# A change to a kernel

A Trainium2 kernel in Tile. Each change is traced through the code before it is run; then its result is given, and at the end why.

## The inputs

The reference program's inputs, by name, type and shape:

~~~text
L0_attn_X: float32 [4, 512, 512]
L0_attn_ln_w: float32 [512]
L0_attn_ln_b: float32 [512]
L0_attn_W_in: float32 [512, 1536]
L0_attn_W_out: float32 [512, 512]
L0_ffn_gate_w: float32 [512, 64]
L0_ffn_bias: float32 [64]
L0_ffn_w_gate: float32 [64, 512, 192]
L0_ffn_w_up: float32 [64, 512, 192]
L0_ffn_w_down: float32 [64, 192, 512]
L0_ffn_ws_gate: float32 [512, 192]
L0_ffn_ws_up: float32 [512, 192]
L0_ffn_ws_down: float32 [192, 512]
~~~

## The kernel

This version passes the check below. Parts that the changes do not touch are left out, as marked.

~~~python
import math
from contextlib import ExitStack
import concourse.bass as bass
import concourse.tile as tile
from concourse import mybir
from concourse.masks import make_identity
from concourse._compat import with_exitstack
F32 = mybir.dt.float32
BF = mybir.dt.bfloat16
U32 = mybir.dt.uint32
AF = mybir.ActivationFunctionType
ALU = mybir.AluOpType
AX = mybir.AxisListType
P = 128
B, S, D = 4, 512, 512
T = B * S
NT = T // P
TPB = S // P
DC = D // P
H, DH = 16, 32
HG = P // DH
NC = H // HG
ROT = DH // 2
E, K, F = 64, 6, 192
G, KG = 8, 4
EG = E // G
FH = F // 2
CAP = 96
NEG = -3.0e38
# ... lines 30 to 53 stand in the diff
    nc = tc.nc
    X = X.flatten_outer_dims()
    out = out.flatten_outer_dims()
    const = ctx.enter_context(tc.tile_pool(name="const", bufs=1))
    small = ctx.enter_context(tc.tile_pool(name="small", bufs=4))
    xp = ctx.enter_context(tc.tile_pool(name="xp", bufs=3))
    wp = ctx.enter_context(tc.tile_pool(name="wp", bufs=WS))
    dram = ctx.enter_context(tc.tile_pool(name="dram", bufs=1, space=bass.MemoryType.DRAM))
    gw = const.tile([P, DC, E], F32, name="gw")
    nc.scalar.dma_start(gw, gate_w.rearrange("(p c) e -> p c e", c=DC))
    bias_b = const.tile([P, E], F32, name="bias_b")
    nc.scalar.dma_start(bias_b, bias.partition_broadcast(P))
# ... lines 66 to 70 left out
    lnw_b = const.tile([P, D], F32, name="lnw_b")
    lnb_b = const.tile([P, D], F32, name="lnb_b")
# ... lines 73 to 77 left out
    before = const.tile([P, P], BF, name="before")
    nc.gpsimd.affine_select(out=before, in_=ones, compare_op=ALU.is_gt, fill=0.0, base=0,
                            pattern=[[1, P]], channel_multiplier=-1)
    ones8 = const.tile([P, G, G], F32, name="ones8")
    nc.gpsimd.memset(ones8, 1.0)
    lower = const.tile([P, G, G], F32, name="lower")
    nc.gpsimd.affine_select(out=lower, in_=ones8, compare_op=ALU.is_gt, fill=0.0, base=0,
                            pattern=[[1, G], [-1, G]], channel_multiplier=0)
    iota_e = const.tile([P, E], F32, name="iota_e")
    nc.gpsimd.iota(iota_e, pattern=[[1, E]], base=0, channel_multiplier=0,
                   allow_small_or_imprecise_dtypes=True)
    iota_1 = const.tile([P, E], F32, name="iota_1")
    nc.gpsimd.iota(iota_1, pattern=[[1, E]], base=1, channel_multiplier=0,
                   allow_small_or_imprecise_dtypes=True)
# ... lines 92 to 97 stand in the diff
        n = len(rows)
        st = small.tile([P, n, 6], F32, tag="st", name="st")
        mv = small.tile([P, n, 2], F32, tag="mv", name="mv")
        for i, r in enumerate(rows):
            nc.vector.bn_stats(st[:, i, :], r)
            nc.vector.bn_aggr(mv[:, i, :], st[:, i, :])
        v = small.tile([P, n], F32, tag="v", name="v")
        nc.vector.tensor_scalar(v, mv[:, :, 1], EPS, None, ALU.add)
        sd = small.tile([P, n], F32, tag="sd", name="sd")
        nc.scalar.activation(sd, v, AF.Sqrt)
        r0 = small.tile([P, n], F32, tag="r0", name="r0")
        nc.vector.reciprocal(r0, sd)
        c = small.tile([P, n], F32, tag="c", name="c")
        nc.vector.tensor_mul(c, v, r0)
        nc.vector.tensor_mul(c, c, r0)
        nc.vector.tensor_scalar(c, c, -0.5, 1.5, ALU.mult, ALU.add)
        rs = small.tile([P, n], F32, tag="rs", name="rs")
        nc.vector.tensor_mul(rs, r0, c)
        return mv, rs
    def normalize(dst, src, mv, rs, i):
        nc.vector.tensor_scalar(dst, src, mv[:, i, 0:1], rs[:, i:i + 1], ALU.subtract, ALU.mult)
    def transposed(dst, src, n, w, rows, pool, copy):
        ps = pool.tile([P, 512], F32, tag="ps", name="ps_t")
        view = ps[:w, :n * rows].rearrange("p (c r) -> p c r", c=n)
        for c in range(n):
            nc.tensor.transpose(view[:, c, :], src[:, c * w:(c + 1) * w], ident[:rows, :rows])
        copy(dst, view)
    BY_SIGMOID, BY_TANH = ("sigmoid", 0.5), ("tanh", 0.25)
    def gate_up(bT, weights, rows, psum, pool, silu=BY_SIGMOID):
        gu = psum.tile([P, 512], F32, tag="ps", name="gu")
        for c in range(DC):
            nc.tensor.matmul(gu[:rows, :2 * F].rearrange("p (w f) -> p w f", w=2),
                             lhsT=bT[:, c, :], rhs=weights[:, :, c, :], start=c == 0, stop=c == DC - 1)
        sg = pool.tile([P, F], F32, tag="sg", name="sg")
        h = pool.tile([P, F], F32, tag="h", name="h")
        if silu is BY_SIGMOID:
            nc.scalar.activation(sg[:rows], gu[:rows, 0:F], AF.Sigmoid)
            nc.vector.tensor_mul(sg[:rows], sg[:rows], gu[:rows, 0:F])
        else:
            nc.scalar.activation(sg[:rows], gu[:rows, 0:F], AF.Tanh, scale=0.5)
# ... lines 138 to 158 stand in the diff
    def load_expert(layer, e, extra):
        slot = (extra if e % (WS + WX) >= WS else wp).tile([P, 2560], F32, tag="w", name="w")
        wgu = slot[:, 0:2 * DC * F].rearrange("p (w c f) -> p w c f", w=2, c=DC)
        wd = slot[:FH, 2 * DC * F:].rearrange("p (c d) -> p c d", c=2)
        nc.sync.dma_start(wgu[:, 0], w_gate[e].rearrange("(p c) f -> p c f", c=DC))
        nc.sync.dma_start(wgu[:, 1], w_up[e].rearrange("(p c) f -> p c f", c=DC))
        nc.sync.dma_start(wd, w_down[e].rearrange("(c p) d -> p c d", p=FH))
        loaded[layer, e] = (wgu, wd)
    class Route:
        def __init__(self, layer, rp, psT, psM, xt_bufs, silu):
            self.layer, self.rp, self.psT, self.psM, self.xt_bufs, self.silu = layer, rp, psT, psM, xt_bufs, silu
            self.before_g = rp.tile([P, E], BF, name="before_g", bufs=1)
            nc.vector.memset(self.before_g, 0.0)
# ... lines 172 to 184 stand in the diff
            self.xT[g, i] = xT
        def score(self, g, i):
            lg = self.psM.tile([P, 512], F32, tag="ps", name="lg")
            for c in range(DC):
                nc.tensor.matmul(lg[:, :E], lhsT=self.xT[g, i][:, c, :], rhs=gw[:, c, :],
                                 start=c == 0, stop=c == DC - 1)
            nc.scalar.copy(self.lgs[g][:, i, :], lg[:, :E])
            if i == TPB - 1:
                scores = self.rp.tile([P, TPB, E], F32, tag="scores", name="scores")
                nc.scalar.activation(scores, self.lgs[g], AF.Sigmoid)
# ... lines 195 to 206 stand in the diff
                nc.vector.tensor_tensor(mt[:, :, 0:w], m1[:, :, 0:w], m1[:, :, w:2 * w], ALU.min)
                nc.vector.tensor_tensor(m1[:, :, 0:w], m1[:, :, 0:w], m1[:, :, w:2 * w], ALU.max)
                nc.vector.tensor_tensor(m2[:, :, 0:w], m2[:, :, 0:w], m2[:, :, w:2 * w], ALU.max)
                nc.vector.tensor_tensor(m2[:, :, 0:w], m2[:, :, 0:w], mt[:, :, 0:w], ALU.max)
            grp = rp.tile([P, TPB, G], F32, tag="grp", name="grp")
# ... lines 212 to 219 stand in the diff
            nc.vector.tensor_tensor(
                eqv, eqv, lower.rearrange("p g j -> p (g j)").unsqueeze(1).to_broadcast([P, TPB, G * G]),
                ALU.mult)
            nc.vector.tensor_add(gt, gt, eq)
            rank = rp.tile([P, TPB, G], F32, tag="rank", name="rank")
            nc.vector.tensor_reduce(rank, gt, AX.X, ALU.add)
            inn = rp.tile([P, TPB * G], F32, tag="inn", name="inn")
            off = rp.tile([P, TPB * G], F32, tag="off", name="off")
            rankf = rank.rearrange("p t g -> p (t g)")
            nc.vector.tensor_scalar(inn, rankf, float(KG), None, ALU.is_lt)
            nc.vector.tensor_scalar(off, rankf, float(KG), NEG, ALU.is_ge, ALU.mult)
            nc.vector.tensor_tensor(gs, gs, inn.unsqueeze(2).to_broadcast([P, TPB * G, EG]), ALU.mult)
            nc.vector.tensor_tensor(gs, gs, off.unsqueeze(2).to_broadcast([P, TPB * G, EG]), ALU.add)
            top = rp.tile([P, TPB, 8], F32, tag="top", name="top")
            topi = rp.tile([P, TPB, 8], U32, tag="topi", name="topi")
            for i in range(TPB):
                nc.vector.max(top[:, i, :], sb[:, i, :])
# ... lines 237 to 243 stand in the diff
            ohk = oh.rearrange("p (k t) e -> p k (t e)", k=K)
            half = K // 2
            nc.vector.tensor_add(ohk[:, 0:half], ohk[:, 0:half], ohk[:, half:K])
            M = rp.tile([P, TPB, E], BF, tag="M", name="M", bufs=2)
            Mf = M.rearrange("p t e -> p (t e)")
            nc.vector.tensor_add(Mf, ohk[:, 0], ohk[:, 1])
            nc.vector.tensor_add(Mf, Mf, ohk[:, 2])
            Ms = rp.tile([P, TPB, E], BF, tag="Ms", name="Ms", bufs=2)
            nc.vector.tensor_copy(Ms[:, 0, :], self.before_g)
            for i in range(1, TPB):
                nc.vector.tensor_add(Ms[:, i, :], Ms[:, i - 1, :], M[:, i - 1, :])
# ... lines 255 to 261 stand in the diff
            nc.vector.reciprocal(den, den)
            nc.vector.tensor_scalar(den, den, W_SCALE, None, ALU.mult)
            nc.vector.tensor_tensor(wt, wt, den.unsqueeze(2).to_broadcast([P, TPB, E]), ALU.mult)
            nc.sync.dma_start(xn_d[self.layer][g * S:(g + 1) * S, D:XW].rearrange("(t p) e -> p t e", p=P), wt)
        def send(self, g):
            rp, M, Ms = self.rp, self.M.pop(g), self.Ms.pop(g)
            pp = self.psM.tile([P, 512], F32, tag="ps", name="pp")
            n = TPB * E
# ... lines 270 to 278 stand in the diff
            ts = rp.tile([P, TPB, 8], F32, tag="top", name="ts")
# ... lines 280 to 294 stand in the diff
                    sent[self.layer].append(ins)
        def gate(self, g, i):
            self.h[g, i] = gate_up(self.xT.pop((g, i)), wsgu, P, self.psM, self.rp, self.silu)
        def turn_h(self, g, i):
            hT = self.rp.tile([FH, 2, P], F32, tag="hT", name="hT")
            transposed(hT, self.h.pop((g, i)), 2, FH, P, self.psT, nc.scalar.copy)
            self.hT[g, i] = hT
        def down(self, g, xs, i):
            t = g * TPB + i
            so = self.psM.tile([P, 512], F32, tag="ps", name="so")
            hT = self.hT.pop((g, i))
            for c in range(2):
                nc.tensor.matmul(so, lhsT=hT[:, c, :], rhs=wsd[:, c, :], start=c == 0, stop=c == 1)
            nc.vector.scalar_tensor_tensor(xs[i], so, self.silu[1], xs[i], ALU.mult, ALU.add)
            nc.sync.dma_start(total[self.layer][0][t * P:(t + 1) * P, :], xs[i])
    def experts(layer, extra, psA, psB, psD):
# ... lines 311 to 317 stand in the diff
            def load_rows(e):
                xr = ep.tile([CAP, XW], F32, tag="xr", name="xr", bufs=GA + 3)
                nc.gpsimd.indirect_dma_start(
                    out=xr, out_offset=None, in_=xn_d[layer],
                    in_offset=bass.IndirectOffsetOnAxis(ap=en[:, e, 0:1].bitcast(U32), axis=0))
                rows[e] = xr
            bTs, hs = {}, {}
            def turn(e):
                bTs[e] = ep.tile([P, DC, CAP], F32, tag="bT", name="bT")
                transposed(bTs[e], rows[e], DC, P, CAP, psA, nc.vector.tensor_copy)
            def turn_h(e):
                hT = ep.tile([FH, 2, CAP], F32, tag="hT", name="hT")
                transposed(hT, hs.pop(e)[:CAP], 2, FH, CAP, psB, nc.scalar.copy)
                return hT
            def down(e, hT):
                wd = loaded.pop((layer, e))[1]
                eo = psD.tile([P, 512], F32, tag="ps", name="eo")
                for c in range(2):
                    nc.tensor.matmul(eo[:CAP], lhsT=hT[:, c, :], rhs=wd[:, c, :],
                                     start=c == 0, stop=c == 1)
                ob = ep.tile([CAP, D], F32, tag="ob", name="ob", bufs=4)
                nc.scalar.activation(ob, eo[:CAP], AF.Copy, scale=rows.pop(e)[:, D + e:D + e + 1])
                nc.gpsimd.indirect_dma_start(
                    out=total[layer][e % 2], in_=ob, in_offset=None,
                    out_offset=bass.IndirectOffsetOnAxis(ap=en[:, e, 0:1].bitcast(U32), axis=0),
                    compute_op=ALU.add)
# ... lines 344 to 346 left out
            for e in range(E + 1):
# ... lines 348 to 351 left out
                if e > 0:
                    hT = turn_h(e - 1)
                if e < E:
                    hs[e] = gate_up(bTs.pop(e), loaded[layer, e][0], CAP, psD, ep)
                if e > 0:
                    down(e - 1, hT)
                    if e + WS + WX - 1 < E:
                        load_expert(layer, e + WS + WX - 1, extra)
    ctx.enter_context(tc.manual_schedule(engines={mybir.EngineType.PE}))
    with ExitStack() as s:
        extra = s.enter_context(tc.tile_pool(name="wx0", bufs=WX))
        psA = s.enter_context(tc.tile_pool(name="psA", bufs=2, space=bass.MemoryType.PSUM))
        psB = s.enter_context(tc.tile_pool(name="psB", bufs=2, space=bass.MemoryType.PSUM))
# ... lines 365 to 371 stand in the diff
                x = (rp if g == B - 1 else xp).tile([P, D], F32, tag=f"x{i}", name=f"x{i}", bufs=1 if g == B - 1 else 3)
                nc.sync.dma_start(x, X[t * P:(t + 1) * P, :])
# ... lines 374 to 407 stand in the diff
        slot = wp.tile([P, 2560], F32, tag="w", name="w")
        win.append(slot[:, 0:DC * D].rearrange("p (c f) -> p c f", c=DC))
        src = W_out if n == 3 else W_in[:, n * D:(n + 1) * D]
        nc.sync.dma_start(win[n], src.rearrange("(c p) f -> p c f", p=P))
    nc.scalar.dma_start(rope_sb, rope.rearrange("(i p) c -> p i c", p=P))
    nc.scalar.dma_start(lnw_b, ln_w.partition_broadcast(P))
    nc.scalar.dma_start(lnb_b, ln_b.partition_broadcast(P))
    with ExitStack() as s:
        qp = s.enter_context(tc.tile_pool(name="qp", bufs=2))
        ap = s.enter_context(tc.tile_pool(name="ap", bufs=2))
# ... lines 418 to 426 stand in the diff
        nc.gpsimd.memset(pick, 0.0)
        for j in range(HG):
            nc.gpsimd.affine_select(out=pick[j * DH:j * DH + DH], in_=pick1[j * DH:j * DH + DH],
                                    compare_op=ALU.is_equal, fill=0.0, base=0,
                                    pattern=[[-1, NC], [0, P]], channel_multiplier=1)
# ... lines 432 to 442 stand in the diff
                odd = ap.tile([P, D], F32, tag="qk", name="odd")
# ... lines 444 to 470 stand in the diff
                                     start=c == 0, stop=c == DC - 1)
                if n == 2:
                    nc.scalar.copy(v[b][:, i, :], pq)
# ... lines 474 to 481 stand in the diff
                    nc.vector.tensor_tensor(
                        rt[:, :, o:ROT:2], qk[:, :, 1 - o:ROT:2],
# ... lines 484 to 514 stand in the diff
                    scs = [psS.tile([P, 2, S], F32, tag="sc", name="sc") for _ in range(2)]
                    for j in range(HG):
                        rows = slice(j * DH, (j + 1) * DH)
                        nc.tensor.matmul(scs[j // 2][:, j % 2, :], lhsT=qT[b][rows, c, q * P:(q + 1) * P],
                                         rhs=kT[b][rows, c, :], start=True, stop=True)
# ... lines 520 to 542 stand in the diff
                    nc.tensor.matmul(scs[j // 2][:, j % 2, :], lhsT=kT[b][rows, c, kt * P:(kt + 1) * P],
                                     rhs=qT[b][rows, c, :], start=True, stop=False)
                for j in range(HG):
# ... lines 546 to 558 stand in the diff
                                     rhs=pTs[j // 2][:, j % 2, :], start=kt == 0, stop=kt == TPB - 1)
                if kt == TPB - 1:
                    nc.vector.tensor_copy(qT[b][:, c, :], cx.pop(c))
# ... lines 562 to 619 stand in the diff
            load_expert(1, e, extra)
        psA = s.enter_context(tc.tile_pool(name="psA1", bufs=2, space=bass.MemoryType.PSUM))
        psB = s.enter_context(tc.tile_pool(name="psB1", bufs=2, space=bass.MemoryType.PSUM))
        psD = s.enter_context(tc.tile_pool(name="psD1", bufs=4, space=bass.MemoryType.PSUM))
        experts(1, extra, psA, psB, psD)
        fin = s.enter_context(tc.tile_pool(name="fin", bufs=4))
        for t in range(NT):
            a = fin.tile([P, D], F32, tag="a", name="a")
            odd = fin.tile([P, D], F32, tag="odd", name="odd")
            nc.sync.dma_start(a, total[1][0][t * P:(t + 1) * P, :])
            nc.scalar.dma_start(odd, total[1][1][t * P:(t + 1) * P, :])
# ... lines 631 to 643 left out
def kernel(**inputs):
# ... lines 645 to 653 left out
    for name, a in given.items():
        arrays[f"in_{name}_dram"] = a
        args.append(nc.dram_tensor(f"in_{name}_dram", a.shape, _mybir.dt.from_np(a.dtype), kind="ExternalInput").ap())
    args.append(nc.dram_tensor("out_0_dram", (B, S, D), _mybir.dt.float32, kind="ExternalOutput").ap())
# ... lines 658 to 661 left out
~~~

## The check

Each version is built for the chip and then run in the instruction-level simulator with its race detector on. The run must end, and the outputs must be finite and agree with the reference within bounds. A version can fail by a data race, a semaphore race, a deadlock, NaN or inf, wrong values, a read of memory that it has not written, or a refusal by the build. The simulator fills memory that was never written with NaN and refuses most reads of bytes that still belong to an earlier tile. Tile gives a tile its slot at its first write; tiles of one tag take their slots in the order in which the code first writes them, while other ready work may be reordered; a deadlock over slots is found when the kernel is built.

## Change 1, to the kernel above

~~~diff
--- before.py
+++ after.py
@@ -30,24 +30,27 @@
 EPS = 1e-5
 ENT = 16
 XW = D + E
-NOSLOT = 1.0e6
 WS, WX = 5, 5
 GA = 5
 W_SCALE = 0.5 * 2.5
-def weave(*parts):
-    live = [[gen, total, 0.0] for gen, total in parts]
-    while live:
-        part = min(live, key=lambda l: l[2] / l[1])
-        try:
-            part[2] += next(part[0])
-        except StopIteration:
-            live.remove(part)
-def chain(*gens):
-    for g in gens:
-        yield from g
-def drain(gen):
-    for _ in gen:
-        pass
+class Pieces:
+    def __init__(self):
+        self.left = []
+    def add(self, pieces):
+        self.left.extend(pieces)
+    def take(self):
+        if self.left:
+            self.left.pop(0)[1]()
+    def short(self):
+        if self.left and self.left[0][0] < 1.0:
+            self.take()
+    def long(self, keep=0):
+        if sum(p[0] >= 1.0 for p in self.left) > keep:
+            self.short()
+            self.take()
+    def all(self):
+        while self.left:
+            self.take()
 @with_exitstack
 def macaron_kernel(ctx: ExitStack, tc: tile.TileContext, X, ln_w, ln_b, W_in, W_out, gate_w, bias,
                    w_gate, w_up, w_down, ws_gate, ws_up, ws_down, rope, out):
@@ -92,6 +95,9 @@
     token = const.tile([P, NT, ENT], F32, name="token")
     nc.gpsimd.memset(token, 0.0)
     nc.gpsimd.iota(token[:, :, 0].bitcast(U32), pattern=[[P, NT]], base=0, channel_multiplier=1)
+    noroom = const.tile([P, 1], F32, name="noroom")
+    nc.gpsimd.iota(noroom, pattern=[[0, 1]], base=CAP * E + 1, channel_multiplier=1,
+                   allow_small_or_imprecise_dtypes=True)
     zero = const.tile([P, XW], F32, name="zero")
     nc.gpsimd.memset(zero, 0.0)
     def norm_stats(rows):
@@ -138,21 +144,20 @@
             nc.vector.scalar_tensor_tensor(sg[:rows], sg[:rows], 1.0, gu[:rows, 0:F], ALU.add, ALU.mult)
         nc.vector.tensor_mul(h[:rows], sg[:rows], gu[:rows, F:2 * F])
         return h
-    queue = [dram.tile([CAP * E, ENT], F32, tag=f"queue{i}", name=f"queue{i}") for i in range(2)]
+    queue = [dram.tile([CAP * E + P, ENT], F32, tag=f"queue{i}", name=f"queue{i}") for i in range(2)]
     xn_d = [dram.tile([T + P, XW], F32, tag=f"xn_d{i}", name=f"xn_d{i}") for i in range(2)]
     total = [[dram.tile([T + P, D], F32, tag=f"total{i}{j}", name=f"total{i}{j}") for j in range(2)]
              for i in range(2)]
     filled = []
-    def fill(layer, pool):
-        empty = pool.tile([CAP, E, ENT], F32, name="empty", bufs=1)
+    def fill(layer, pool, tag, bufs):
+        empty = pool.tile([P, E, ENT], F32, tag=tag, name="empty", bufs=bufs)
         nc.gpsimd.memset(empty, 0.0)
         nc.gpsimd.iota(empty[:, :, 0].bitcast(U32), pattern=[[0, E]], base=T, channel_multiplier=1)
-        filled.append(nc.scalar.dma_start(queue[layer].rearrange("(p e) r -> p e r", p=CAP), empty).ins)
-        nc.scalar.dma_start(xn_d[layer][T:T + P, :], zero)
-    def clear(layer):
-        nc.scalar.dma_start(total[layer][0][T:T + P, :], zero[:, :D])
-        nc.scalar.dma_start(total[layer][1].rearrange("(t p) d -> p t d", p=P),
-                            zero[:, :D].unsqueeze(1).to_broadcast([P, NT + 1, D]))
+        filled.append(nc.sync.dma_start(queue[layer][:CAP * E].rearrange("(p e) r -> p e r", p=CAP), empty[:CAP]).ins)
+        return [filled[-1], nc.sync.dma_start(xn_d[layer][T:T + P, :], zero).ins,
+                nc.sync.dma_start(total[layer][0][T:T + P, :], zero[:, :D]).ins]
+    def clear(layer, tiles):
+        return [nc.sync.dma_start(total[layer][1][t * P:(t + 1) * P, :], zero[:, :D]).ins for t in tiles]
     SENT = mybir.DependencyInfo(mybir.DependencyClass.Sync, mybir.DependencyReason.DATA)
     sent = [[], []]
     loaded = {}
@@ -172,13 +177,17 @@
             self.stats, self.xT, self.lgs, self.h, self.hT = {}, {}, {}, {}, {}
             self.M, self.Ms, self.scores = {}, {}, {}
         def begin(self, g, xs):
-            self.stats[g] = norm_stats(xs)
+            mv, rs = norm_stats(xs)
+            off = small.tile([P, TPB], F32, tag="off", name="off")
+            nc.vector.scalar_tensor_tensor(off, mv[:, :, 0], -1.0, rs, ALU.mult, ALU.mult)
+            self.stats[g] = rs, off
             self.lgs[g] = self.rp.tile([P, TPB, E], F32, tag="lgs", name="lgs")
         def turn(self, g, xs, i):
             t = g * TPB + i
             xn = self.rp.tile([P, D], F32, tag="xn", name="xn")
-            normalize(xn.rearrange("p (c q) -> p q c", c=DC),
-                      xs[i].rearrange("p (q c) -> p q c", c=DC), *self.stats[g], i)
+            rs, off = self.stats[g]
+            nc.scalar.activation(xn.rearrange("p (c q) -> p q c", c=DC), xs[i].rearrange("p (q c) -> p q c", c=DC),
+                                 AF.Identity, scale=rs[:, i:i + 1], bias=off[:, i:i + 1])
             nc.sync.dma_start(xn_d[self.layer][t * P:(t + 1) * P, 0:D], xn)
             xT = self.rp.tile([P, DC, P], F32, tag="xT", name="xT", bufs=self.xt_bufs)
             transposed(xT, xn, DC, P, P, self.psT, nc.scalar.copy)
@@ -195,12 +204,12 @@
                 self.scores[g] = scores
         def choose(self, g):
             rp, scores = self.rp, self.scores[g]
-            sb = rp.tile([P, TPB, E], F32, tag="sb", name="sb")
+            sb = rp.tile([P, TPB, E], F32, tag="sb", name="sb", bufs=1)
             nc.vector.tensor_tensor(sb, scores, bias_b.unsqueeze(1).to_broadcast([P, TPB, E]), ALU.add)
             gs = sb.rearrange("p t (g e) -> p (t g) e", g=G)
-            m1 = rp.tile([P, TPB * G, 4], F32, tag="m1", name="m1")
-            m2 = rp.tile([P, TPB * G, 4], F32, tag="m2", name="m2")
-            mt = rp.tile([P, TPB * G, 2], F32, tag="mt", name="mt")
+            m1 = rp.tile([P, TPB * G, 4], F32, tag="m1", name="m1", bufs=1)
+            m2 = rp.tile([P, TPB * G, 4], F32, tag="m2", name="m2", bufs=1)
+            mt = rp.tile([P, TPB * G, 2], F32, tag="mt", name="mt", bufs=1)
             nc.vector.tensor_tensor(m1, gs[:, :, 0:4], gs[:, :, 4:8], ALU.max)
             nc.vector.tensor_tensor(m2, gs[:, :, 0:4], gs[:, :, 4:8], ALU.min)
             for w in (2, 1):
@@ -212,8 +221,8 @@
             nc.vector.tensor_add(grp.rearrange("p t g -> p (t g)"), m1[:, :, 0], m2[:, :, 0])
             other = grp.unsqueeze(2).to_broadcast([P, TPB, G, G])
             own = grp.unsqueeze(3).to_broadcast([P, TPB, G, G])
-            gt = rp.tile([P, TPB, G, G], F32, tag="gt", name="gt")
-            eq = rp.tile([P, TPB, G, G], F32, tag="eq", name="eq")
+            gt = rp.tile([P, TPB, G, G], F32, tag="gt", name="gt", bufs=1)
+            eq = rp.tile([P, TPB, G, G], F32, tag="eq", name="eq", bufs=1)
             nc.vector.tensor_tensor(gt, other, own, ALU.is_gt)
             nc.vector.tensor_tensor(eq, other, own, ALU.is_equal)
             eqv = eq.rearrange("p t g j -> p t (g j)")
@@ -237,7 +246,7 @@
                 nc.vector.max_index(topi[:, i, :], top[:, i, :], sb[:, i, :])
             idf = rp.tile([P, K, TPB], F32, tag="idf", name="idf")
             nc.vector.tensor_copy(idf, topi[:, :, 0:K].rearrange("p t k -> p k t"))
-            oh = rp.tile([P, K * TPB, E], BF, tag="oh", name="oh")
+            oh = rp.tile([P, K * TPB, E], BF, tag="oh", name="oh", bufs=1)
             nc.vector.tensor_tensor(oh, iota_e.unsqueeze(1).to_broadcast([P, K * TPB, E]),
                                     idf.rearrange("p k t -> p (k t)").unsqueeze(2).to_broadcast([P, K * TPB, E]),
                                     ALU.is_equal)
@@ -255,7 +264,7 @@
             if g < NT // TPB - 1:
                 nc.vector.tensor_add(self.before_g, Ms[:, TPB - 1, :], M[:, TPB - 1, :])
             self.M[g], self.Ms[g] = M, Ms
-            wt = rp.tile([P, TPB, E], F32, tag="gt", name="wt")
+            wt = rp.tile([P, TPB, E], F32, tag="gt", name="wt", bufs=1)
             nc.vector.tensor_tensor(wt, scores, M, ALU.mult)
             den = rp.tile([P, TPB], F32, tag="den", name="den")
             nc.vector.tensor_reduce(den, wt, AX.X, ALU.add)
@@ -270,9 +279,9 @@
             nc.tensor.matmul(pp[:, :n], lhsT=before, rhs=M.rearrange("p t e -> p (t e)"), start=True, stop=False)
             nc.tensor.matmul(pp[:, :n], lhsT=ones, rhs=Ms.rearrange("p t e -> p (t e)"), start=False, stop=True)
             ppv = pp[:, :n].rearrange("p (t e) -> p t e", t=TPB)
-            val = rp.tile([P, TPB, E], F32, tag="eq", name="val")
+            val = rp.tile([P, TPB, E], F32, tag="eq", name="val", bufs=1)
             nc.vector.scalar_tensor_tensor(val, ppv, float(CAP), M, ALU.is_lt, ALU.mult)
-            sl = rp.tile([P, TPB, E], F32, tag="sb", name="sl")
+            sl = rp.tile([P, TPB, E], F32, tag="sb", name="sl", bufs=1)
             nc.vector.scalar_tensor_tensor(sl, ppv, float(E), iota_1.unsqueeze(1).to_broadcast([P, TPB, E]),
                                            ALU.mult, ALU.add)
             nc.vector.tensor_tensor(sl, sl, val, ALU.mult)
@@ -280,15 +289,14 @@
             for i in range(TPB):
                 nc.vector.max(ts[:, i, :], sl[:, i, :])
             none = rp.tile([P, TPB, 8], F32, tag="none", name="none")
-            nc.vector.tensor_scalar(none, ts, 0.0, NOSLOT, ALU.is_equal, ALU.mult)
+            nc.vector.tensor_scalar(none, ts, 0.0, noroom, ALU.is_equal, ALU.mult)
             slot = rp.tile([P, TPB, 8], U32, tag="slot", name="slot", bufs=2)
             nc.vector.scalar_tensor_tensor(slot, ts, -1.0, none, ALU.add, ALU.add)
             for i in range(TPB):
                 for k in range(K):
                     ins = nc.gpsimd.indirect_dma_start(
                         out=queue[self.layer], in_=token[:, g * TPB + i, :], in_offset=None,
-                        out_offset=bass.IndirectOffsetOnAxis(ap=slot[:, i, k:k + 1], axis=0),
-                        bounds_check=E * CAP - 1, oob_is_err=False).ins
+                        out_offset=bass.IndirectOffsetOnAxis(ap=slot[:, i, k:k + 1], axis=0)).ins
                     tc.add_manual_dep(ins, filled[self.layer].name, SENT, reason="after the empty entries")
                     tc.declare_no_dep(ins, group=f"sent{self.layer}", reason="entries of their own")
                     tc.add_to_no_dep_group(f"sent{self.layer}", ins)
@@ -311,7 +319,7 @@
         with ExitStack() as s:
             ep = s.enter_context(tc.tile_pool(name=f"ep{layer}", bufs=2))
             en = ep.tile([CAP, E, ENT], F32, name="en", bufs=1)
-            ins = nc.sync.dma_start(en, queue[layer].rearrange("(p e) r -> p e r", p=CAP))
+            ins = nc.sync.dma_start(en, queue[layer][:CAP * E].rearrange("(p e) r -> p e r", p=CAP))
             for to in sent[layer]:
                 tc.add_manual_dep(ins.ins, to.name, SENT, reason="all entries are in place")
             rows = {}
@@ -365,7 +373,7 @@
         psD = s.enter_context(tc.tile_pool(name="psD", bufs=4, space=bass.MemoryType.PSUM))
         with ExitStack() as f:
             rp = f.enter_context(tc.tile_pool(name="rp0", bufs=2))
-            fill(0, rp)
+            f.enter_context(tc.manual_schedule(engines={mybir.EngineType.SP}))
             xs = []
             for t in range(NT):
                 g, i = divmod(t, TPB)
@@ -374,34 +382,42 @@
                 if i == 0:
                     xs.append([])
                 xs[g].append(x)
-            for e in range(WS + WX):
-                load_expert(0, e, extra)
-            route = Route(0, rp, psA, psD, 8, BY_SIGMOID)
+                if t == 2 * TPB - 1:
+                    fill(0, rp, "empty", 1)
+            route = Route(0, rp, psA, psD, 12, BY_SIGMOID)
             route.begin(0, xs[0])
             for i in range(TPB + 1):
                 if i < TPB:
                     route.turn(0, xs[0], i)
                 if i > 0:
                     route.score(0, i - 1)
+            rest = [lambda e=e: load_expert(0, e, extra) for e in range(WS + WX)]
+            rest += [lambda n=n: clear(0, (2 * n, 2 * n + 1)) for n in range(NT // 2)] + [lambda: clear(0, (NT,))]
+            def some(n):
+                for _ in range(min(n, len(rest))):
+                    rest.pop(0)()
+            some(2)
             for g in range(B):
                 if g + 1 < B:
                     route.begin(g + 1, xs[g + 1])
                 route.choose(g)
-                if g == 1:
-                    clear(0)
-                for i in range(TPB + 1):
-                    if g + 1 < B and i < TPB:
-                        route.turn(g + 1, xs[g + 1], i)
-                    if i > 0:
-                        route.turn_h(g, i - 1)
-                    if i < TPB:
-                        route.gate(g, i)
-                        if g + 1 < B:
-                            route.score(g + 1, i)
-                    if i == TPB:
+                parts = [(n, i) for n in ((g,) if g < 2 else (2, 3) if g == B - 1 else ()) for i in range(TPB)]
+                for j in range(max(len(parts), TPB) + 1):
+                    if g + 1 < B and j < TPB:
+                        route.turn(g + 1, xs[g + 1], j)
+                        some(2)
+                    if 0 < j <= len(parts):
+                        route.turn_h(*parts[j - 1])
+                    if j < len(parts):
+                        route.gate(*parts[j])
+                    if g + 1 < B and j < TPB:
+                        route.score(g + 1, j)
+                    if j == TPB:
                         route.send(g)
-                    if i > 0:
-                        route.down(g, xs[g], i - 1)
+                    if 0 < j <= len(parts):
+                        n, i = parts[j - 1]
+                        route.down(n, xs[n], i)
+            some(len(rest))
         experts(0, extra, psA, psB, psD)
     win = []
     for n in range(4):
@@ -418,9 +434,8 @@
         rp = s.enter_context(tc.tile_pool(name="rp1", bufs=1))
         psS = s.enter_context(tc.tile_pool(name="psS", bufs=3, space=bass.MemoryType.PSUM))
         psT = s.enter_context(tc.tile_pool(name="psT", bufs=2, space=bass.MemoryType.PSUM))
-        route = Route(1, rp, psT, psT, 4, BY_TANH)
-        fill(1, rp)
-        clear(1)
+        s.enter_context(tc.manual_schedule(engines={mybir.EngineType.Activation}))
+        route = Route(1, rp, psT, psT, 3, BY_TANH)
         pick1 = ap.tile([P, NC, P], F32, tag="qk", name="pick1")
         nc.gpsimd.memset(pick1, 1.0)
         pick = qp.tile([P, NC, P], F32, name="pick", bufs=1)
@@ -432,11 +447,8 @@
         nmq = qp.tile([P, TPB, P], F32, name="nmq", bufs=1)
         nc.gpsimd.memset(nmq, 0.0)
         nmv = nmq.rearrange("p q (j r) -> p q j r", j=HG)
-        xs, qT, kT, v, nmT = {}, {}, {}, {}, {}
-        def qkv(b):
-            qT[b] = qp.tile([P, DC, S], F32, tag="qT", name="qT")
-            kT[b] = qp.tile([P, DC, S], F32, tag="kT", name="kT")
-            v[b] = qp.tile([P, TPB, D], F32, tag="v", name="v")
+        xs, stats, qT, kT, v, nmT, hold = {}, {}, {}, {}, {}, {}, {}
+        def collect(b):
             xs[b] = []
             for i in range(TPB):
                 x = xp.tile([P, D], F32, tag=f"x{i}", name=f"x{i}")
@@ -444,27 +456,28 @@
                 rows = slice((b * TPB + i) * P, (b * TPB + i + 1) * P)
                 nc.sync.dma_start(x, total[0][0][rows, :])
                 nc.sync.dma_start(odd, total[0][1][rows, :])
-                nc.gpsimd.tensor_add(x, x, odd)
+                nc.vector.tensor_add(x, x, odd)
                 xs[b].append(x)
-            yield 0.1
-            mv, rs = norm_stats(xs[b])
-            yield 0.1
+            stats[b] = norm_stats(xs[b])
+        def prepare(b):
+            qT[b] = qp.tile([P, DC, S], F32, tag="qT", name="qT")
+            kT[b] = qp.tile([P, DC, S], F32, tag="kT", name="kT")
+            v[b] = qp.tile([P, TPB, D], F32, tag="v", name="v")
             ls = [v[b][:, i, :] for i in range(TPB)]
             for i in range(TPB):
-                normalize(ls[i], xs[b][i], mv, rs, i)
-                nc.gpsimd.tensor_add(xs[b][i], xs[b][i], ls[i])
-                yield 0.1
-            mv, rs = norm_stats(ls)
-            yield 0.1
-            lTs = {}
+                normalize(ls[i], xs[b][i], *stats[b], i)
+            stats[b] = norm_stats(ls)
+        def qkv(b):
+            ls, lTs, qks = [v[b][:, i, :] for i in range(TPB)], {}, {}
             def turn(i):
-                l = ls[i]
-                normalize(l, l, mv, rs, i)
-                nc.gpsimd.tensor_mul(l, l, lnw_b)
-                nc.gpsimd.tensor_add(l, l, lnb_b)
+                l, (mv, rs) = ls[i], stats[b]
+                nc.vector.tensor_add(xs[b][i], xs[b][i], l)
+                ln = ap.tile([P, D], F32, tag="qk", name="ln")
+                nc.vector.scalar_tensor_tensor(ln, l, mv[:, i, 0:1], lnw_b, ALU.subtract, ALU.mult)
+                nc.vector.scalar_tensor_tensor(ln, ln, rs[:, i:i + 1], lnb_b, ALU.mult, ALU.add)
                 lTs[i] = ap.tile([P, DC, P], F32, tag="lT", name="lT")
-                transposed(lTs[i], l, DC, P, P, psT, nc.scalar.copy)
-            def project(i, n):
+                transposed(lTs[i], ln, DC, P, P, psT, nc.scalar.copy)
+            def proj(i, n):
                 pq = psT.tile([P, 512], F32, tag="ps", name="pq")
                 for c in range(DC):
                     nc.tensor.matmul(pq, lhsT=lTs[i][:, c, :], rhs=win[n][:, c, :],
@@ -474,8 +487,8 @@
                     return
                 qk = ap.tile([P, H, DH], F32, tag="qk", name="qk")
                 rt = ap.tile([P, H, ROT], F32, tag="rt", name="rt")
-                qkf = qk.rearrange("p h d -> p (h d)")
-                nc.scalar.copy(qkf, pq)
+                qks[i, n] = qk.rearrange("p h d -> p (h d)")
+                nc.scalar.copy(qks[i, n], pq)
                 cosb = rope_sb[:, i, 0:ROT].unsqueeze(1).to_broadcast([P, H, ROT])
                 sinb = rope_sb[:, i, ROT:2 * ROT]
                 for o in range(2):
@@ -484,31 +497,52 @@
                         sinb[:, o:ROT:2].unsqueeze(1).to_broadcast([P, H, ROT // 2]), ALU.mult)
                 nc.vector.tensor_tensor(qk[:, :, 0:ROT], qk[:, :, 0:ROT], cosb, ALU.mult)
                 nc.vector.tensor_add(qk[:, :, 0:ROT], qk[:, :, 0:ROT], rt)
-                return qkf
-            def heads(i, n, qkf):
+            def heads(i, n):
                 to = (qT, kT)[n][b][:, :, i * P:(i + 1) * P]
                 if n == 0:
-                    transposed(to, qkf, DC, P, P, psT, lambda d, f: nc.scalar.activation(
+                    transposed(to, qks.pop((i, n)), DC, P, P, psT, lambda d, f: nc.scalar.activation(
                         d, f, AF.Copy, scale=1.0 / math.sqrt(DH)))
                 else:
-                    transposed(to, qkf, DC, P, P, psT, nc.scalar.copy)
-            turn(0)
-            yield 0.5
+                    transposed(to, qks.pop((i, n)), DC, P, P, psT, nc.scalar.copy)
+            pieces = [(0.5, lambda: turn(0))]
             for i in range(TPB):
-                q = project(i, 0)
-                yield 3.4
-                k = project(i, 1)
-                yield 3.4
-                heads(i, 0, q)
-                yield 0.5
-                project(i, 2)
-                yield 3.4
+                pieces.append((3.4, lambda i=i: proj(i, 0)))
                 if i + 1 < TPB:
-                    turn(i + 1)
-                    yield 0.5
-                heads(i, 1, k)
-                yield 0.5
-        def sums(b):
+                    pieces.append((0.5, lambda i=i: turn(i + 1)))
+                pieces.append((3.4, lambda i=i: proj(i, 1)))
+                pieces.append((0.5, lambda i=i: heads(i, 0)))
+                pieces.append((3.4, lambda i=i: proj(i, 2)))
+                pieces.append((0.5, lambda i=i: heads(i, 1)))
+            return pieces
+        def project(b):
+            def part(q):
+                po = psT.tile([P, 512], F32, tag="ps", name="po")
+                for c in range(NC):
+                    nc.tensor.matmul(po, lhsT=qT[b][:, c, q * P:(q + 1) * P], rhs=win[3][:, c, :],
+                                     start=c == 0, stop=c == NC - 1)
+                nc.vector.tensor_add(xs[b][q], xs[b][q], po)
+                if q == TPB - 1:
+                    route.begin(b, xs[b])
+            return [(3.4, lambda q=q: part(q)) for q in range(TPB)]
+        def behind(b):
+            pieces = [(0.5, lambda: route.turn(b, xs[b], 0))]
+            def scored(i):
+                route.score(b, i)
+                if i + 1 < TPB:
+                    route.turn(b, xs[b], i + 1)
+                else:
+                    route.choose(b)
+            def gated(i):
+                if i > 0:
+                    route.down(b, xs[b], i - 1)
+                route.gate(b, i)
+            for i in range(TPB):
+                pieces.append((1.4, lambda i=i: scored(i)))
+                pieces.append((4.3, lambda i=i: gated(i)))
+                pieces.append((0.3, lambda i=i: route.turn_h(b, i)))
+            pieces.append((1.7, lambda: route.down(b, xs[b], TPB - 1)))
+            return pieces
+        def sums(b, pieces, keep):
             sm = qp.tile([P, TPB, HG, NC], F32, tag="sm", name="sm")
             for c in range(NC):
                 for q in range(TPB):
@@ -520,23 +554,23 @@
                     for pair in range(2):
                         nc.vector.tensor_reduce(nmv[:, q, 2 * pair:2 * pair + 2, c], scs[pair], AX.X, ALU.max,
                                                 negate=True)
-                        for u in range(2):
-                            j = 2 * pair + u
-                            nc.scalar.activation(scs[pair][:, u, :], scs[pair][:, u, :], AF.Exp,
-                                                 bias=nmq[:, q, j * DH + c:j * DH + c + 1],
-                                                 accum_out=sm[:, q, j, c:c + 1])
-                    yield 0.9
+                    pieces.short()
+                    for j in range(HG):
+                        nc.scalar.activation(scs[j // 2][:, j % 2, :], scs[j // 2][:, j % 2, :], AF.Exp,
+                                             bias=nmq[:, q, j * DH + c:j * DH + c + 1],
+                                             accum_out=sm[:, q, j, c:c + 1])
+                    pieces.long(keep)
             nc.scalar.activation(sm, sm, AF.Ln)
             nc.vector.tensor_tensor(nmv[:, :, :, 0:NC], nmv[:, :, :, 0:NC], sm, ALU.subtract)
+        def rows_of_sums(b):
             nmT[b] = qp.tile([P, S], F32, tag="nmT", name="nmT", bufs=1)
             ps = psT.tile([P, 512], F32, tag="ps", name="ps_m")
             for q in range(TPB):
                 nc.tensor.transpose(ps[:, q * P:(q + 1) * P], nmq[:, q, :], ident)
             nc.scalar.copy(nmT[b], ps)
-            yield 0.5
-        def context(b):
+        def context(b, pieces, room):
             cx = {}
-            def exps(c, kt):
+            def scores(c, kt):
                 scs = [psS.tile([P, 2, S], F32, tag="sc", name="sct") for _ in range(2)]
                 for j in range(HG):
                     rows = slice(j * DH, (j + 1) * DH)
@@ -546,13 +580,19 @@
                     rows = slice(j * DH, j * DH + NC)
                     nc.tensor.matmul(scs[j // 2][:, j % 2, :], lhsT=pick[rows, c, :],
                                      rhs=nmT[b][rows, :], start=False, stop=True)
+                return scs
+            def exps(scs):
                 pTs = [ap.tile([P, 2, S], F32, tag="pT", name="pT", bufs=4) for _ in range(2)]
                 for pair in range(2):
                     nc.scalar.activation(pTs[pair], scs[pair], AF.Exp)
                 return pTs
             def values(c, kt, pTs):
                 if kt == 0:
-                    cx[c] = psT.tile([P, S], F32, tag="ps", name="cx")
+                    if room:
+                        cx[c] = psT.tile([P, 512], F32, tag="ps", name="cx")
+                    elif c % 2 == 0:
+                        both = psS.tile([P, 2, S], F32, tag="sc", name="cx")
+                        cx[c], cx[c + 1] = both[:, 0, :], both[:, 1, :]
                 for j in range(HG):
                     h = c * HG + j
                     nc.tensor.matmul(cx[c][j * DH:(j + 1) * DH, :], lhsT=v[b][:, kt, h * DH:(h + 1) * DH],
@@ -562,58 +602,58 @@
             held = None
             for c in range(NC):
                 for kt in range(TPB):
-                    pTs = exps(c, kt)
-                    yield 1.7
+                    scs = scores(c, kt)
+                    pieces.short()
+                    pTs = exps(scs)
                     if held is not None:
                         values(*held)
-                        yield 0.8
+                    pieces.long()
                     held = (c, kt, pTs)
             values(*held)
-            yield 0.8
-        def project(b):
-            for q in range(TPB):
-                po = psT.tile([P, 512], F32, tag="ps", name="po")
-                for c in range(NC):
-                    nc.tensor.matmul(po, lhsT=qT[b][:, c, q * P:(q + 1) * P], rhs=win[3][:, c, :],
-                                     start=c == 0, stop=c == NC - 1)
-                nc.vector.tensor_add(xs[b][q], xs[b][q], po)
-                yield 3.4
-        def behind(b):
-            route.begin(b, xs[b])
-            for i in range(TPB):
-                route.turn(b, xs[b], i)
-                yield 0.5
-                route.score(b, i)
-                yield 0.9
-            route.choose(b)
-            for i in range(TPB):
-                route.gate(b, i)
-                yield 2.6
-                route.turn_h(b, i)
-                yield 0.3
-                route.down(b, xs[b], i)
-                yield 1.7
-            route.send(b)
-            yield 0.3
+        work = Pieces()
         load_expert(1, 0, None)
-        drain(qkv(0))
+        for b in range(2):
+            collect(b)
+            prepare(b)
+        work.add(qkv(0))
+        work.all()
+        first = small.tile([P, 1], F32, tag="first", name="first")
+        started = nc.vector.tensor_copy(first, kT[0][:, DC - 1, S - 1:S]).ins
+        for ins in fill(1, ap, "pT", 4) + clear(1, range(NT + 1)):
+            tc.add_manual_dep(ins, started.name, SENT, reason="behind the loads of the sums")
         for b in range(B):
-            beside = []
             if b > 0:
-                beside.append(project(b - 1))
+                if b + 1 < B:
+                    prepare(b + 1)
+                work.add(project(b - 1))
             if b + 1 < B:
-                beside.append(qkv(b + 1))
-            weave((sums(b), 14.5), (chain(*beside), 13.8 * (b > 0) + 52.0 * (b + 1 < B)))
+                work.add(qkv(b + 1))
+            if b == B - 1:
+                work.add(behind(b - 1))
+            sums(b, work, 2 if b in (0, B - 1) else 0)
             if b + 2 == B:
+                work.all()
                 for e in range(1, 4):
                     load_expert(1, e, None)
+            elif b < B - 1:
+                work.all()
+            if 0 < b < B - 1:
+                work.add(behind(b - 1))
+            for _ in range(3 if 0 < b < B - 1 else 2):
+                work.take()
+            rows_of_sums(b)
+            context(b, work, b in (0, B - 1))
+            work.all()
             if b > 0:
-                weave((context(b), 42.0), (behind(b - 1), 27.0))
-            else:
-                drain(context(b))
-        drain(project(B - 1))
+                route.send(b - 1)
+            if b + 2 < B:
+                collect(b + 2)
+        for p in project(B - 1):
+            p[1]()
         load_expert(1, 4, None)
-        drain(behind(B - 1))
+        for p in behind(B - 1):
+            p[1]()
+        route.send(B - 1)
     with ExitStack() as s:
         extra = s.enter_context(tc.tile_pool(name="wx1", bufs=WX))
         for e in range(WS, WS + WX):
~~~

### Trace

1. Hunks, in order.
 - `NOSLOT`, `weave`, `chain` and `drain` go; `Pieces` arrives.
 - `noroom` [P,1] F32 is added to const.
 - `queue` grows to CAP*E+P rows; `fill`/`clear` move to SP, and `empty` becomes [P,E,ENT].
 - Routing normalizes on ScalarE with a new `off` tile in small.
 - Tags sb, m1, m2, mt, gt, eq and oh get bufs=1.
 - The scatter loses its bounds check.
 - Layer 0 gets manual SP order, xT bufs 12, a `rest` list and a shared-expert schedule of `parts`.
 - Attention gets manual Activation order, xT bufs 3, `collect`/`prepare`/piece lists, and `cx` in psT or psS.
 - Layer 1 `empty` takes tag pT, behind `started`.

2. Dump slots. `noroom` is 6145+p. For ts=0, none=6145+p and slot=-1+6145+p=6144+p, at most 6271, inside 6272 rows. For ts≠0, none=0 and slot=ts-1, as before. One immediate and one fp32 [P,1] pointer is a legal operand pair. The iota on GpSimd writes `noroom` before any send. `en` reads only `queue[layer][:CAP*E]`, so dump rows are never read.

3. Are dump rows written twice? T*K/E = 192 tokens per expert against CAP 96, so many entries drop. Within one DMA each partition has its own dump row, so no index repeats. Across DMAs, (i,k) and (i,k+1) can both write row 6144+p. The Trainium skill says DMAs on one queue are not ordered in their writes. `tc.declare_no_dep(ins, group=f"sent{self.layer}"...)` covers exactly this set and stands unchanged, and the bytes are dead. Whether the detector honours the group or looks at concrete rows is not printed. This stays a possible B, not a demonstrated one.

4. Fill coverage. `empty` has ids T+p, and `empty[:CAP]` goes to rows 0..6143. xn_d and total[.][0] pad rows T..T+127 are zeroed. For total[0][1], `clear` runs on pairs (0,1)..(14,15) and then (16). `rest` has 10+9=19 items: 2 at first, up to 24 in three groups, and `some(len(rest))` afterwards. All rows are written before experts(0). Layer 1 clears 17 tiles. Every scatter still depends on `filled[self.layer]`.

5. Layer 0 slots in code order, for manual SP and PE. The xT load peaks at 8: g=2 gates nothing and turns group 3 beside group 2; g=3 drains `parts` of 8. Twelve suffice. At g=3 j runs 0..8, send at j=4, down of part 7 at j=8; at g=2 j runs 0..4, send at 4. h and hT each hold one live tile. The `wt` DMA in choose(g) waits on scores already issued on PE. The expert loads find ten free slots. No SP wait points later in code.

6. Shared bufs=1 tags. gt is last read by the rank reduce before `wt`; eq before `val`; sb is read by max_index in choose before `sl` in send, and send(g) precedes choose(g+1). Each serves one tile at a time, so no circular slot.

7. Layer 0 space, in bytes, with the unseen const tiles sized from their uses.
 - Const: 1024+256+6144+4096+2048+2048+512+512+256+256+256+256+256+256+1024+32+2304 = 21536.
 - Small: eight tags, 320 per set, ×4, plus `first` 128 = 1408.
 - xp 24576; wp and wx 102400.
 - rp0: x 8192, empty 4096, before_g 128, xn 4096, xT 24576, lgs and scores 4096, sb/m1/m2/mt 2304, grp 256, gt/eq 2048, rank/inn/off 768, top/topi 512, idf 192, oh 3072, M/Ms 2048, den 64, none/slot 512, sg/h 3072, hT 2048 = 62080.
 - Total 212000 against the skill's approximate 208 KiB = 212992. It fits by 992 bytes on that reading; padding rules leave a small doubt. Attention shrinks (xT, and `empty` inside pT, both 4096 bytes).

8. ScalarE normalization: off = -mean*rs, so scale*x+bias = (x-mean)*rs. Operands are [P,1] fp32 pointers. Rounding differs slightly; a routing flip near a tie is conceivable, not shown.

9. Attention, values. prepare(b) writes the first norm into v and takes its statistics; turn(i) adds it to x, then (l-mean)*lnw, *rs + lnb, equal to the old form. l is read in turn(i) before proj(i,2) overwrites v[b][:, i]. Pieces bind i by default and b by the function argument.

10. ap tags. For qk (two): proj(i,0) holds A, turn(i+1) uses B for `ln` and ends it, proj(i,1) takes B, heads(i,0) frees A, heads(i,1) frees B. lT: i and i+1 live until proj(i,2), two slots. `odd` in collect(b+2) runs only after work.all. `empty` takes one pT slot; its DMA waits on `started`, issued earlier after heads(3,1) wrote kT[0], so the slot is released without a circle.

11. Small rs/mv, four slots: collect0, prepare0, collect1, prepare1, collect2, prepare2, begin0, collect3, prepare3, begin1, begin2, begin3. When begin0 comes, collect1's is consumed; when prepare3 comes, collect2's is; when begin2 comes, begin0's is, after behind(0). x tags: collect(b+2) leaves b, b+1, b+2, three slots.

12. qT and kT (two): project(b-1) is queued before qkv(b+1), so the old qT is read before heads overwrite it. v[b-1] ends in context(b-1). xT in layer 1: at most two live. `send(b-1)` follows work.all, after choose. Loads of experts 1..3 at b=2 follow work.all, so win[0..2] are free; expert 4 follows the last project.

13. PSUM: psS 3×2 banks plus psT 2 fill 8 banks. With room, cx holds one psT slot and every piece uses one tile at a time in the other. Without room, `both` holds one psS slot and scores need two, released by `exps` before the next pair. At c=2, values(1,3) copies the old cx out before values(2,0) claims the new one. cx[c] and cx[c+1] lie in separate banks, so the copy and the next matmuls do not meet there. In-order ACT and PE streams agree with code order.

14. Sums at b=3: 13 long pieces (4 project, 9 behind), keep 2, so 11 run within 16 trips; the rest go by `take`, context and work.all before send(2). begin(2) in part(3) precedes behind(2)'s first turn. nmq is read by rows_of_sums before the next sums writes it.

15. Forecast: no certain fault is found. The riskiest new access is the repeated write of dump rows by unordered scatters, closed by the `declare_no_dep` group and by `[:CAP*E]` on the read; a detector going by concrete rows would make it B. The tight layer 0 space ranks next. A pass is the likelier outcome.

Verdict before the run: it passes the check (chance of passing: 69 in 100).

### Result

The version failed with a data race.

~~~text
RaceCondition: Single-core race (core 0)
WRITE(queue0_105) without proper synchronization with prior op WRITE(queue0_105) that updates DMASW7_49 to 32, but this WRITE only waited on DMASW7_49 >= 16. Both are SDMA packets (numbered per (queue, engine) ring, over the whole run, in the order their producers registered them): prior is packet #15 on SWDGE queue 0 (qPoolDynamic) engine 9; current is packet #16 on SWDGE queue 0 (qPoolDynamic) engine 9: same ring (engine 9), but no packet from #15 up to (not including) #16 carries DMB or WB, and a bit on the later packet itself orders nothing before it. Remedy: DMB or WB on the earlier packe [cut]
Prior Instruction I-596 :  PL DMACopy wait:S[DMASW7_49]>=16 out=[dt.float32@queue0_105_set:[[16, 6272], [1, 16]]] in=[dt.float32@token_98_set+32:[[256, 128], [1, 16]], dt.uint32@slot_547_set+19:[[32, 128], [1, 1]], R[Pool_last_index_594]] queue=qPoolDynamic mode=Copy oob_is_err=True cce_op=AluOpType.bypass single_packet=False ant_dge_precooked=False  update:S[DMASW7_49]+=16
Current Instruction I-599 :  PL DMACopy wait:S[DMASW0_49]>=32 out=[dt.float32@queue0_105_set:[[16, 6272], [1, 16]]] in=[dt.float32@token_98_set+32:[[256, 128], [1, 16]], dt.uint32@slot_547_set+20:[[32, 128], [1, 1]], R[Pool_last_index_597]] queue=qPoolDynamic mode=Copy oob_is_err=True cce_op=AluOpType.bypass single_packet=False ant_dge_precooked=False  update:S[DMASW0_49]+=16
~~~

## Trying a fix

Step 3 found it: prior I-596 (`slot_547_set+19`, i=2, k=3) and current I-599 (`+20`, k=4) both put dropped entries in row 6144+p, as packets #15 and #16 of engine 9's ring, unordered. Every scatter needs dump rows of its own, across k, i and g.

~~~diff
--- before.py
+++ after.py
@@ -96,7 +96,4 @@
     nc.gpsimd.memset(token, 0.0)
     nc.gpsimd.iota(token[:, :, 0].bitcast(U32), pattern=[[P, NT]], base=0, channel_multiplier=1)
-    noroom = const.tile([P, 1], F32, name="noroom")
-    nc.gpsimd.iota(noroom, pattern=[[0, 1]], base=CAP * E + 1, channel_multiplier=1,
-                   allow_small_or_imprecise_dtypes=True)
     zero = const.tile([P, XW], F32, name="zero")
     nc.gpsimd.memset(zero, 0.0)
@@ -145,5 +142,5 @@
         nc.vector.tensor_mul(h[:rows], sg[:rows], gu[:rows, F:2 * F])
         return h
-    queue = [dram.tile([CAP * E + P, ENT], F32, tag=f"queue{i}", name=f"queue{i}") for i in range(2)]
+    queue = [dram.tile([CAP * E + NT * K * P, ENT], F32, tag=f"queue{i}", name=f"queue{i}") for i in range(2)]
     xn_d = [dram.tile([T + P, XW], F32, tag=f"xn_d{i}", name=f"xn_d{i}") for i in range(2)]
     total = [[dram.tile([T + P, D], F32, tag=f"total{i}{j}", name=f"total{i}{j}") for j in range(2)]
@@ -290,5 +287,7 @@
                 nc.vector.max(ts[:, i, :], sl[:, i, :])
             none = rp.tile([P, TPB, 8], F32, tag="none", name="none")
-            nc.vector.tensor_scalar(none, ts, 0.0, noroom, ALU.is_equal, ALU.mult)
+            nc.gpsimd.iota(none, pattern=[[K * P, TPB], [P, 8]], base=CAP * E + 1 + g * TPB * K * P,
+                           channel_multiplier=1, allow_small_or_imprecise_dtypes=True)
+            nc.vector.scalar_tensor_tensor(none, ts, 0.0, none, ALU.is_equal, ALU.mult)
             slot = rp.tile([P, TPB, 8], U32, tag="slot", name="slot", bufs=2)
             nc.vector.scalar_tensor_tensor(slot, ts, -1.0, none, ALU.add, ALU.add)
~~~

Scatter (g,i,k) dumps at 6144+((4g+i)*6+k)*128+p, at most 18431 of 18432 rows, so no two used indices meet; columns 6 and 7 are never scattered. The values are exact in fp32, and `en` still reads 6144 rows. SBUF does not grow, since `none` takes the iota. New risks are its first write on GpSimd and a later fault, in attention or layer 1, that this stop hid. Chance of passing: 73 in 100.

The patched version passed the check.

The run confirms that giving each scatter rows of its own ends the race, and that no second fault lay behind it; it was not run on a chip. This cures the fault for the check: no two scatters now write the same dump row. It gives up 12160 more DRAM rows in each `queue` and makes VectorE's `none` wait for a GpSimd `iota` in every `send`. "Every scatter needs" is too strong, since waits between clashing scatters would also serve.

## Why change 1 failed

Within one ring a write after an earlier write is not ordered; the message says so, and the Trainium skill's DMA page agrees. `declare_no_dep` takes away the wait that Tile would add between two scatters for sharing `queue`, so only disjoint rows would keep I-596 and I-599 apart here. Before the change `bounds_check=E * CAP - 1` made drops write nothing. A chip run would likely be unharmed (not run): `en` loads only `queue[layer][:CAP * E]`, so the raced bytes are never read.

On a chip. Only the checker objects to this; by the code and the pages no harm to the result on a chip follows (not run).

The trace in hindsight. Step 3 reached the fault and then set it aside, resting on `declare_no_dep(ins, group=f"sent{self.layer}"...)`, which "covers exactly this set and stands unchanged". That call only tells Tile to add no wait. Its stated reason, "entries of their own", held while drops were skipped by `bounds_check`, and the printed diff shows it becoming false. Dead bytes excuse the values, not unordered writes before a check that looks for them.

Step 15 repeats the error by calling the group a line that closes the risk. The row arithmetic of steps 2 and 3 recounts correctly. The build accepted the space of step 7, and the patched version adds nothing to it in SBUF. The rounding doubt of step 8 is shared by the patched version, which passed.

To carry over. When a change turns skipped scatter entries into writes to a spare row, check that each scatter exempted from ordering has rows of its own, or that a wait still orders the scatters that share a row, since `declare_no_dep` removes waits and its stated reason must still hold.
